# A change to a kernel

A Trainium2 kernel in Tile for eight cores. Each change is traced through the code before it is run; then its result is given, and at the end why.

## The inputs

From the reference program:

~~~python
kernel_name = 'mk_decoder_preln_d1_seqx_r4_25435a'
~~~

The reference program's inputs, by name, type and shape, before any split over the cores:

~~~text
x: bfloat16 [8, 512, 256]
ctx_1024: bfloat16 [8, 64, 256]
L0_attn_Wq: bfloat16 [256, 256]
L0_attn_bq: bfloat16 [256]
L0_attn_Wk: bfloat16 [256, 256]
L0_attn_bk: bfloat16 [256]
L0_attn_Wv: bfloat16 [256, 256]
L0_attn_bv: bfloat16 [256]
L0_attn_Wo: bfloat16 [256, 256]
L0_xattn_ln_gamma: bfloat16 [256]
L0_xattn_ln_beta: bfloat16 [256]
L0_xattn_w_q: bfloat16 [256, 1024]
L0_xattn_w_kv: bfloat16 [256, 2048]
L0_xattn_w_out: bfloat16 [1024, 256]
L0_xattn_b_out: bfloat16 [256]
L0_xattn_gate: bfloat16 [1]
L0_ffn_proj: bfloat16 [256, 16]
L0_ffn_C1: bfloat16 [16, 128]
L0_ffn_Win1: bfloat16 [257, 128]
L0_ffn_Wout1: bfloat16 [1024, 128]
L0_ffn_C2: bfloat16 [16, 128]
L0_ffn_Win2: bfloat16 [1025, 128]
L0_ffn_Wout2: bfloat16 [256, 128]
~~~

## The kernel

This version passes the check below. Lines that stand in the diff are not repeated here, as marked.

~~~python
import numpy as np
import ml_dtypes
import concourse.bass as bass
import concourse.tile as tile
from concourse import mybir
from concourse.kernels.custom_comms.mesh import tile_mesh_allgather_device
BF = mybir.dt.bfloat16
F32 = mybir.dt.float32
AF = mybir.ActivationFunctionType
OP = mybir.AluOpType
AX = mybir.AxisListType
def input_shard_spec():
    b = ("core_a", "core_b", "hbm")
    return {"x": (b, None, None), "ctx_1024": (b, None, None)}
# ... lines 15 to 39 stand in the diff
    V, S, G, T, SP = nc.vector, nc.scalar, nc.gpsimd, nc.tensor, nc.sync
    x_in = ins["x"]
    out = outs[0]
    cb_np, cf_np = _consts()
    cb_d = nc.inline_tensor(cb_np, name="cb_c")
    cf_d = nc.inline_tensor(cf_np, name="cf_c")
    from contextlib import ExitStack
# ... lines 47 to 140 stand in the diff
            for i, s in enumerate(src):
                V.bn_stats(st[:, i, :], s)
                V.bn_aggr(mv[:, i, :], st[:, i, :])
            lr = wp.tile([128, n], F32, name=name + "lr")
            r = wp.tile([128, n], F32, name=name + "r")
# ... lines 146 to 342 stand in the diff
            mv = wp.tile([128, 2], F32, name="gmv")
            V.bn_stats(st[:], lg[:])
            V.bn_aggr(mv[:], st[:])
            lr = wp.tile([128, 1], F32, name="glr")
            rh = wp.tile([128, 1], F32, name="grh")
            S.activation(lr[:], mv[:, 1:2], AF.Ln, bias=epsc(1e-5))
            S.activation(rh[:], lr[:], AF.Exp, scale=-0.5, bias=epsc(float(-np.log(2.0))))
            so = wp.tile([128, 16], F32, name="so")
            tmp = wp.tile([128, 16], F32, name="gtmp")
            V.max(so[:, 0:8], lg[:])
            V.match_replace(tmp[:], so[:, 0:8], lg[:], -3.0e38)
            V.max(so[:, 8:16], tmp[:])
            zz = wp.tile([128, 32], F32, name="zz")
            zu = wp.tile([128, 16], F32, name="zu")
            V.tensor_scalar(zz[:, 0:16], so[:], so[:, 0:1], rh[:], op0=OP.subtract, op1=OP.mult)
            V.tensor_scalar(zu[:], lg[:], so[:, 0:1], rh[:], op0=OP.subtract, op1=OP.mult)
            V.tensor_tensor(zz[:, 16:32], zz[:, 0:16], zz[:, 0:16], op=OP.mult)
            cs = wp.tile([128, 32], F32, name="cs")
            V.tensor_tensor_scan(cs[:], m32, zz[:], 0.0, op0=OP.mult, op1=OP.add)
            mean = wp.tile([128, 16], F32, name="mean")
            V.tensor_tensor(mean[:], cs[:, 0:16], invk, op=OP.mult)
            t = wp.tile([128, 16], F32, name="gt")
            V.tensor_tensor(t[:], cs[:, 0:16], mean[:], op=OP.mult)
            V.scalar_tensor_tensor(t[:], t[:], 1.0, cs[:, 16:32], op0=OP.add, op1=OP.subtract)
            dl = wp.tile([128, 16], F32, name="dl")
            V.scalar_tensor_tensor(dl[:], t[:], 0.0, invk, op0=OP.max, op1=OP.mult)
            dc = wp.tile([128, 16], F32, name="dc")
# ... lines 370 to 376 stand in the diff
            cnt = wp.tile([128, 1], F32, name="cnt")
            V.scalar_tensor_tensor(t[:], w[:], 0.0, dl[:], op0=OP.add, op1=OP.is_le, accum_out=cnt[:])
            tau = wp.tile([128, 16], F32, name="tau")
            V.tensor_tensor(tau[:], mean[:], sq[:], op=OP.subtract)
# ... lines 381 to 428 stand in the diff
~~~

## The check

Each version is built for the chip and then run in the instruction-level simulator with its race detector on. The run must end, and the outputs must be finite and agree with the reference within bounds. A version can fail by a data race, a semaphore race, a deadlock, NaN or inf, wrong values, a read of memory that it has not written, or a refusal by the build. The simulator fills memory that was never written with NaN and refuses most reads of bytes that still belong to an earlier tile. Tile gives a tile its slot at its first write; tiles of one tag take their slots in the order in which the code first writes them, while other ready work may be reordered; a deadlock over slots is found when the kernel is built. The race detector takes semaphore waits and drains, with what follows from them, as order. Queue order serves between TensorE's matmuls and transposes, except in the row-tile case below; on another engine it does not order a compute instruction's write after an earlier compute instruction's read, whatever the distance. It also counts as data races, when nothing orders them, two engines on one PSUM bank and 32-partition quadrant, reads included; two matmuls from different row tiles of one tiling mode into one bank and quadrant; and two Pool instructions in which different Q7 cores both read or both write the same 16 partitions, the cores being counted from each operand's start partition. A wait on an engine's compute instruction covers its earlier compute instructions. Most reads of SBUF or PSUM bytes last written under another tensor's name are refused, padding included.

## Change 1, to the kernel above

~~~diff
--- before.py
+++ after.py
@@ -15,25 +15,23 @@
 def _consts():
     bf = ml_dtypes.bfloat16
     ident = np.eye(128, dtype=np.float32)
-    blk = np.zeros((128, 2), np.float32)
-    blk[:64, 0] = 1.0
-    blk[64:, 1] = 1.0
+    blk = np.zeros((128, 8, 16), np.float32)
+    for hp in range(8):
+        blk[:64, hp, 2 * hp] = 1.0
+        blk[64:, hp, 2 * hp + 1] = 1.0
     sel = np.zeros((128, 8, 128), np.float32)
     for h in range(16):
         sel[h, h // 2, (h % 2) * 64 : (h % 2) * 64 + 64] = 1.0
-    cb = np.concatenate([ident, blk, sel.reshape(128, 1024)], axis=1).astype(bf)
+    cb = np.concatenate([ident, blk.reshape(128, 128), sel.reshape(128, 1024)], axis=1).astype(bf)
     invk = np.tile(1.0 / np.arange(1, 17, dtype=np.float32), (128, 1))
     kv = np.tile(np.arange(1, 17, dtype=np.float32), (128, 1))
     m32 = np.ones((128, 32), np.float32)
     m32[:, 0] = 0.0
     m32[:, 16] = 0.0
-    aug = np.zeros((128, 4), np.float32)
-    for j in range(4):
-        aug[32 * j + 16, 0] = 1.0
-        aug[32 * j + 17, 1] = 1.0
-        aug[32 * j + 16, 2] = -4.0e9
-        aug[32 * j + 17, 3] = -4.0e9
-    cf = np.concatenate([invk, kv, m32, aug], axis=1).astype(np.float32)
+    msk = np.ones((128, 2), np.float32)
+    msk[127, 0] = 0.0
+    msk[0, 1] = 0.0
+    cf = np.concatenate([invk, kv, m32, msk], axis=1).astype(np.float32)
     return cb, cf
 def kernel(tc, ins, outs):
     nc = tc.nc
@@ -47,94 +45,107 @@
     with ExitStack() as es:
         cp = es.enter_context(tc.tile_pool(name="const", bufs=1))
         wp = es.enter_context(tc.tile_pool(name="work", bufs=2))
-        ps = es.enter_context(tc.tile_pool(name="ps", bufs=3, space=bass.MemoryType.PSUM))
-        pm = es.enter_context(tc.tile_pool(name="pm", bufs=2, space=bass.MemoryType.PSUM))
+        ps = es.enter_context(tc.tile_pool(name="ps", bufs=2, space=bass.MemoryType.PSUM))
+        px_ = es.enter_context(tc.tile_pool(name="px", bufs=1, space=bass.MemoryType.PSUM))
+        pm = es.enter_context(tc.tile_pool(name="pm", bufs=1, space=bass.MemoryType.PSUM))
+        mt = pm.tile([128, 2, 256], F32, name="mt")
+        pvt = pm.tile([128, 3, 8, 17], F32, name="pvt")
         def const(shape, dt, name):
             return cp.tile(shape, dt, name=name)
         def slot():
             return ps.tile([128, 1024], F32, name="slot")
-        def misc(shape, dt=F32):
-            return pm.tile(shape, dt, name="misc")
+        def xslot(shape=(128, 1024), dt=F32):
+            return px_.tile(list(shape), dt, name="xslot")
+        turn = [0]
+        def misc(shape, dt=F32, k=None):
+            if k is None:
+                k = turn[0] = 1 - turn[0]
+            v = mt[:, k, :]
+            if dt == BF:
+                v = v.bitcast(BF)
+            n = int(np.prod(shape[1:]))
+            v = v[0 : shape[0], 0:n]
+            if len(shape) == 3:
+                v = v.rearrange("p (a b) -> p a b", a=shape[1])
+            return v
+        S.preload_act_table_set("natural_log_exp_and_others")
         x_sb = const([128, 4, 256], BF, "x_sb")
         xv = x_in[0].rearrange("(i p) e -> p i e", p=128)
-        cb = const([128, 128 + 2 + 1024], BF, "cb")
-        cf = const([128, 68], F32, "cf")
+        cb = const([128, 128 + 128 + 1024], BF, "cb")
+        cf = const([128, 66], F32, "cf")
         wqk = const([128, 2, 2, 256], BF, "wqk")
         rows = const([128, 128], BF, "rows")
-        G.memset(rows[:], 0.0)
-        SP.dma_start(out=x_sb[:, 0:2, :], in_=xv[:, 0:2, :])
-        S.dma_start(out=wqk[:, 0], in_=ins["L0_attn_Wq"].rearrange("(a p) e -> p a e", p=128))
-        SP.dma_start(out=x_sb[:, 2:4, :], in_=xv[:, 2:4, :])
-        S.dma_start(out=wqk[:, 1], in_=ins["L0_attn_Wk"].rearrange("(a p) e -> p a e", p=128))
-        G.dma_start(out=cb[:, 0:130], in_=cb_d[:, 0:130])
-        G.dma_start(out=cf[:], in_=cf_d[:, :])
+        rows2 = const([128, 128], BF, "rows2")
         wv = const([128, 2, 256], BF, "wv")
         wo = const([128, 2, 256], BF, "wo")
         bvb = const([128, 256], BF, "bvb")
+        ctx = const([64, 256], BF, "ctx")
+        wkv = const([128, 2, 2048], BF, "wkv")
+        wxq = const([128, 2, 1024], BF, "wxq")
+        wxo = const([128, 8, 256], BF, "wxo")
+        gb = const([128, 257], BF, "gb")
+        proj = const([128, 2, 16], BF, "proj")
+        c12 = const([16, 2, 128], BF, "c12")
+        win1 = const([128, 2, 128], BF, "win1")
+        wout1 = const([128, 8, 128], BF, "wout1")
+        win2 = const([128, 8, 128], BF, "win2")
+        wout2 = const([128, 2, 128], BF, "wout2")
+        wqkT = const([128, 2, 2, 16, 32], BF, "wqkT")
+        Vs = const([128, 4, 16, 17], BF, "Vs")
+        kvbd = const([128, 2, 8, 128], BF, "kvbd")
+        def two(n):
+            return ins[n].rearrange("(a p) e -> p a e", p=128)
+        V.memset(rows[:], 0.0)
+        V.memset(wqkT[:], 0.0)
+        V.memset(rows2[:], 0.0)
+        V.memset(Vs[:, :, :, 16:17], 1.0)
         rv = rows.rearrange("p (j d) -> p j d", j=4)
-        SP.dma_start(out=rv[0:4, :, 0:16], in_=ins["L0_attn_bq"].rearrange("(g j d) -> g j d", g=4, j=4))
-        SP.dma_start(out=rv[4:8, :, 0:16], in_=ins["L0_attn_bk"].rearrange("(g j d) -> g j d", g=4, j=4))
-        SP.dma_start(out=rows[8:10, :], in_=ins["L0_xattn_ln_gamma"].rearrange("(a p) -> a p", a=2))
-        SP.dma_start(out=rows[10:12, :], in_=ins["L0_xattn_ln_beta"].rearrange("(a p) -> a p", a=2))
-        SP.dma_start(out=rows[12:13, :], in_=ins["L0_ffn_Win1"][256:257, :])
-        SP.dma_start(out=rows[13:14, :], in_=ins["L0_ffn_Win2"][1024:1025, :])
-        S.dma_start(out=wv[:], in_=ins["L0_attn_Wv"].rearrange("(a p) e -> p a e", p=128))
+        SP.dma_start(out=x_sb[:, 0:2, :], in_=xv[:, 0:2, :])
+        G.dma_start(out=cb[:, 0:128], in_=cb_d[:, 0:128])
+        SP.dma_start(out=x_sb[:, 2:4, :], in_=xv[:, 2:4, :])
+        SP.dma_start(out=wqk[:, 1], in_=two("L0_attn_Wk"))
+        SP.dma_start(out=wqk[:, 0], in_=two("L0_attn_Wq"))
+        G.dma_start(out=rv[0:4, :, 0:16], in_=ins["L0_attn_bq"].rearrange("(g j d) -> g j d", g=4, j=4))
+        G.dma_start(out=rv[4:8, :, 0:16], in_=ins["L0_attn_bk"].rearrange("(g j d) -> g j d", g=4, j=4))
+        SP.dma_start(out=wv[:], in_=two("L0_attn_Wv"))
         G.dma_start(out=bvb[:], in_=ins["L0_attn_bv"][:].unsqueeze(0).broadcast_to([128, 256]))
-        S.dma_start(out=wo[:], in_=ins["L0_attn_Wo"].rearrange("(a p) e -> p a e", p=128))
-        ctx = const([64, 256], BF, "ctx")
+        G.dma_start(out=cf[:], in_=cf_d[:, :])
+        SP.dma_start(out=wo[:], in_=two("L0_attn_Wo"))
         SP.dma_start(out=ctx[:], in_=ins["ctx_1024"][0])
-        wkv = const([128, 2, 2048], BF, "wkv")
-        SP.dma_start(out=wkv[:], in_=ins["L0_xattn_w_kv"].rearrange("(a p) e -> p a e", p=128))
-        wxq = const([128, 2, 1024], BF, "wxq")
-        SP.dma_start(out=wxq[:], in_=ins["L0_xattn_w_q"].rearrange("(a p) e -> p a e", p=128))
-        wxo = const([128, 8, 256], BF, "wxo")
-        SP.dma_start(out=wxo[:], in_=ins["L0_xattn_w_out"].rearrange("(a p) e -> p a e", p=128))
-        gb = const([128, 257], BF, "gb")
+        SP.dma_start(out=wkv[:], in_=two("L0_xattn_w_kv"))
+        SP.dma_start(out=wxq[:], in_=two("L0_xattn_w_q"))
+        SP.dma_start(out=wxo[:], in_=two("L0_xattn_w_out"))
+        G.memset(kvbd[:, 0], 0.0)
+        G.memset(kvbd[:, 1], 0.0)
+        G.dma_start(out=rows2[0:2, :], in_=ins["L0_xattn_ln_gamma"].rearrange("(a p) -> a p", a=2))
+        G.dma_start(out=rows2[2:4, :], in_=ins["L0_xattn_ln_beta"].rearrange("(a p) -> a p", a=2))
+        G.dma_start(out=rows2[4:5, :], in_=ins["L0_ffn_Win1"][256:257, :])
+        G.dma_start(out=rows2[5:6, :], in_=ins["L0_ffn_Win2"][1024:1025, :])
         G.dma_start(out=gb[:, 0:256], in_=ins["L0_xattn_b_out"][:].unsqueeze(0).broadcast_to([128, 256]))
         G.dma_start(out=gb[:, 256:257], in_=ins["L0_xattn_gate"][:].unsqueeze(0).broadcast_to([128, 1]))
-        G.dma_start(out=cb[:, 130:], in_=cb_d[:, 130:])
-        proj = const([128, 2, 16], BF, "proj")
-        G.dma_start(out=proj[:], in_=ins["L0_ffn_proj"].rearrange("(a p) e -> p a e", p=128))
-        c12 = const([128, 2, 128], BF, "c12")
-        G.memset(c12[:], 0.0)
-        G.dma_start(out=c12[0:16, 0, :], in_=ins["L0_ffn_C1"][:, :])
-        G.dma_start(out=c12[0:16, 1, :], in_=ins["L0_ffn_C2"][:, :])
-        win1 = const([128, 2, 128], BF, "win1")
+        G.dma_start(out=cb[:, 128:], in_=cb_d[:, 128:])
+        SP.dma_start(out=proj[:], in_=two("L0_ffn_proj"))
+        SP.dma_start(out=c12[:, 0, :], in_=ins["L0_ffn_C1"][:, :])
+        SP.dma_start(out=c12[:, 1, :], in_=ins["L0_ffn_C2"][:, :])
         SP.dma_start(out=win1[:], in_=ins["L0_ffn_Win1"][0:256, :].rearrange("(a p) r -> p a r", p=128))
-        wout1 = const([128, 8, 128], BF, "wout1")
-        SP.dma_start(out=wout1[:], in_=ins["L0_ffn_Wout1"].rearrange("(a p) r -> p a r", p=128))
-        win2 = const([128, 8, 128], BF, "win2")
+        SP.dma_start(out=wout1[:], in_=two("L0_ffn_Wout1"))
         SP.dma_start(out=win2[:], in_=ins["L0_ffn_Win2"][0:1024, :].rearrange("(a p) r -> p a r", p=128))
-        wout2 = const([128, 2, 128], BF, "wout2")
-        SP.dma_start(out=wout2[:], in_=ins["L0_ffn_Wout2"].rearrange("(a p) r -> p a r", p=128))
+        SP.dma_start(out=wout2[:], in_=two("L0_ffn_Wout2"))
         ident = cb[:, 0:128]
-        blk = cb[:, 128:130]
-        sel = cb[:, 130:].rearrange("p (a c) -> p a c", a=8)
+        blk = cb[:, 128:256].rearrange("p (a c) -> p a c", a=8)
+        sel = cb[:, 256:].rearrange("p (a c) -> p a c", a=8)
         invk = cf[:, 0:16]
         kvec = cf[:, 16:32]
         m32 = cf[:, 32:64]
-        aug = cf[:, 64:68]
-        wqkT = const([128, 2, 2, 16, 32], BF, "wqkT")
-        G.memset(wqkT[:], 0.0)
-        Vs = const([128, 4, 16, 17], BF, "Vs")
-        G.memset(Vs[:], 1.0)
-        kvbd = const([128, 2, 8, 128], BF, "kvbd")
-        G.memset(kvbd[:], 0.0)
-        rpad = [const([128, 128], BF, f"rpad{i}") for i in range(2)]
-        apad = [const([128, 128], BF, f"apad{i}") for i in range(2)]
-        for t in rpad + apad:
-            G.memset(t[:], 0.0)
-        S.preload_act_table_set("natural_log_exp_and_others")
-        for w in range(2):
-            for ec in range(2):
-                p = misc([128, 256], BF)
-                for fc in range(2):
-                    T.transpose(p[:, fc * 128 : fc * 128 + 128], wqk[:, w, fc, ec * 128 : ec * 128 + 128], ident)
-                S.copy(wqkT[:, w, ec, :, 0:16], p.rearrange("p (h d) -> p h d", h=16))
-        pr = misc([128, 128], BF)
-        T.transpose(pr[:], rows[:], ident)
-        cols = const([128, 14], F32, "cols")
-        S.copy(cols[:], pr[:, 0:14])
+        _eps = {}
+        def epsc(v):
+            if v not in _eps:
+                t = const([128, 1], F32, f"eps{len(_eps)}")
+                V.memset(t[:], v)
+                _eps[v] = t
+            return _eps[v][:]
+        for v in (1e-5, 1e-10, float(-np.log(2.0))):
+            epsc(v)
         def stats(src, n, name, eps, scale=1.0, lnb=0.0):
             st = wp.tile([128, n, 6], F32, name=name + "st")
             mv = wp.tile([128, n, 2], F32, name=name + "mv")
@@ -146,197 +157,213 @@
             S.activation(lr[:], mv[:, :, 1], AF.Ln, bias=epsc(eps), scale=scale)
             S.activation(r[:], lr[:], AF.Exp, scale=-0.5, bias=lnb)
             return mv, r
-        _eps = {}
-        def epsc(v):
-            if v not in _eps:
-                t = const([128, 1], F32, f"eps{len(_eps)}")
-                V.memset(t[:], v)
-                _eps[v] = t
-            return _eps[v][:]
-        for v in (1e-5, 1e-10, float(-np.log(2.0))):
-            epsc(v)
-        mv0, r0 = stats([x_sb[:, i, :] for i in range(4)], 4, "ln0", 1e-5)
         xnT = const([128, 2, 512], BF, "xnT")
-        for i in range(4):
-            xn = wp.tile([128, 256], BF, name="xn")
-            V.tensor_scalar(xn[:], x_sb[:, i, :], mv0[:, i, 0:1], r0[:, i : i + 1], op0=OP.subtract, op1=OP.mult)
-            p = misc([128, 2, 128], BF)
-            for ec in range(2):
-                T.transpose(p[:, ec, :], xn[:, ec * 128 : ec * 128 + 128], ident)
-            if i % 2 == 0:
-                S.copy(xnT[:, :, i * 128 : i * 128 + 128], p[:])
+        cols = const([128, 8], F32, "cols")
+        for h in range(2):
+            mv0, r0 = stats([x_sb[:, 2 * h + i, :] for i in range(2)], 2, "ln0", 1e-5)
+            p = misc([128, 2, 256], BF)
+            for i in range(2):
+                xn = wp.tile([128, 256], BF, name="xn")
+                V.tensor_scalar(xn[:], x_sb[:, 2 * h + i, :], mv0[:, i, 0:1], r0[:, i : i + 1], op0=OP.subtract, op1=OP.mult)
+                for ec in range(2):
+                    T.transpose(p[:, ec, i * 128 : i * 128 + 128], xn[:, ec * 128 : ec * 128 + 128], ident)
+            V.tensor_copy(xnT[:, :, h * 256 : h * 256 + 256], p[:])
+        def wT(w):
+            for ec in range(2):
+                p = misc([128, 256], BF)
+                for fc in range(2):
+                    T.transpose(p[:, fc * 128 : fc * 128 + 128], wqk[:, w, fc, ec * 128 : ec * 128 + 128], ident)
+                S.copy(wqkT[:, w, ec, :, 0:16], p.rearrange("p (h d) -> p h d", h=16))
+        wT(1)
+        pr = misc([128, 8], BF)
+        T.transpose(pr[:], rows[0:8, :], ident[0:8, 0:8])
+        V.tensor_copy(cols[:], pr[:])
+        wT(0)
+        QT = const([128, 4, 4, 128], BF, "QT")
+        KT = const([128, 4, 512], BF, "KT")
+        def kproj(g, eng):
+            p = slot() if g % 2 == 0 else xslot()
+            for ec in range(2):
+                T.matmul(p[:, 0:512], lhsT=wqkT[:, 1, ec, 4 * g : 4 * g + 4, :].rearrange("p h d -> p (h d)"), rhs=xnT[:, ec, :], start=ec == 0, stop=ec == 1)
+            if eng == 0:
+                S.activation(KT[:, g, :], p[:, 0:512], AF.Identity, bias=cols[:, 4 + g : 5 + g])
             else:
-                V.tensor_copy(xnT[:, :, i * 128 : i * 128 + 128], p[:])
-        QT = const([128, 4, 512], BF, "QT")
-        KT = const([128, 4, 512], BF, "KT")
-        for g in range(4):
-            for w, dst in ((1, KT), (0, QT)):
-                p = misc([128, 512])
-                for ec in range(2):
-                    T.matmul(p[:], lhsT=wqkT[:, w, ec, 4 * g : 4 * g + 4, :].rearrange("p h d -> p (h d)"), rhs=xnT[:, ec, :], start=ec == 0, stop=ec == 1)
-                bcol = cols[:, (4 if w else 0) + g : (4 if w else 0) + g + 1]
-                if w:
-                    S.activation(dst[:, g, :], p[:], AF.Identity, bias=bcol)
-                else:
-                    V.tensor_scalar(dst[:, g, :], p[:], bcol, None, op0=OP.add)
-                c0 = 0 if w == 0 else 511
-                c1 = 511 if w == 0 else 0
-                a0 = 0 if w == 0 else 2
-                V.tensor_scalar(dst[:, g, c0 : c0 + 1], dst[:, g, c0 : c0 + 1], aug[:, a0 : a0 + 1], None, op0=OP.add)
-                V.tensor_scalar(dst[:, g, c1 : c1 + 1], dst[:, g, c1 : c1 + 1], aug[:, a0 + 1 : a0 + 2], None, op0=OP.add)
-        def transp4(src, dst, eng):
+                V.tensor_scalar(KT[:, g, :], p[:, 0:512], cols[:, 4 + g : 5 + g], None, op0=OP.add)
+        def qproj(i):
+            p = xslot()
+            for g in range(4):
+                for ec in range(2):
+                    T.matmul(p[:, g * 128 : g * 128 + 128], lhsT=wqkT[:, 0, ec, 4 * g : 4 * g + 4, :].rearrange("p h d -> p (h d)"), rhs=xnT[:, ec, i * 128 : i * 128 + 128], start=ec == 0, stop=ec == 1)
+            V.tensor_tensor(QT[:, i], p[:, 0:512].rearrange("p (g q) -> p g q", g=4), cols[:, 0:4].unsqueeze(2).broadcast_to([128, 4, 128]), op=OP.add)
+        kproj(0, 0)
+        qproj(0)
+        kproj(1, 1)
+        def transp4(src, dst):
             p = misc([128, 2, 256], BF)
             for ec in range(2):
                 for fc in range(2):
                     T.transpose(p[:, ec, fc * 128 : fc * 128 + 128], src[:, fc, ec * 128 : ec * 128 + 128], ident)
-            eng(dst, p[:])
+            V.tensor_copy(dst, p[:])
         wvT = const([128, 2, 256], BF, "wvT")
-        transp4(wv, wvT[:], V.tensor_copy)
-        for kt in range(4):
-            p = misc([128, 256])
-            for ec in range(2):
-                T.matmul(p[:], lhsT=xnT[:, ec, kt * 128 : kt * 128 + 128], rhs=wvT[:, ec, :], start=ec == 0, stop=ec == 1)
-            V.tensor_tensor(Vs[:, kt, :, 0:16], p.rearrange("p (h d) -> p h d", h=16), bvb.rearrange("p (h d) -> p h d", h=16), op=OP.add)
+        def vproj():
+            transp4(wv, wvT[:])
+            for kt in range(4):
+                p = misc([128, 256])
+                for ec in range(2):
+                    T.matmul(p[:], lhsT=xnT[:, ec, kt * 128 : kt * 128 + 128], rhs=wvT[:, ec, :], start=ec == 0, stop=ec == 1)
+                V.tensor_tensor(Vs[:, kt, :, 0:16], p.rearrange("p (h d) -> p h d", h=16), bvb.rearrange("p (h d) -> p h d", h=16), op=OP.add)
+        atts = {}
         def sa(i):
-            att = wp.tile([128, 256], BF, name="att")
-            for g in range(4):
-                sl = [slot(), slot()]
-                for kt in range(4):
-                    for j in range(4):
-                        T.matmul(
-                            sl[j // 2][:, (j % 2) * 512 + kt * 128 : (j % 2) * 512 + kt * 128 + 128],
-                            lhsT=KT[32 * j : 32 * j + 32, g, kt * 128 : kt * 128 + 128],
-                            rhs=QT[32 * j : 32 * j + 32, g, i * 128 : i * 128 + 128],
-                            start=True, stop=True,
-                        )
-                P = wp.tile([128, 4, 4, 128], BF, name="P", bufs=3)
-                for a in range(2):
-                    S.activation(P[:, 2 * a : 2 * a + 2].rearrange("p a b c -> p (a b c)"), sl[a][:], AF.Exp, scale=0.25)
-                o = misc([128, 4, 17])
-                for j in range(4):
-                    for kt in range(4):
-                        T.matmul(o[:, j, :], lhsT=P[:, j, kt, :], rhs=Vs[:, kt, 4 * g + j, :], start=kt == 0, stop=kt == 3)
-                r = wp.tile([128, 4], F32, name="sar")
+            att = wp.tile([128, 256], BF, name="att", bufs=4)
+            atts[i] = att
+            for gp in range(2):
+                o = pvt[:, (2 * i + gp) % 3]
+                for g in (2 * gp, 2 * gp + 1):
+                    for hf in range(2):
+                        sl = slot()
+                        for kt in range(4):
+                            for j2 in range(2):
+                                j = 2 * hf + j2
+                                T.matmul(
+                                    sl[:, j2 * 512 + kt * 128 : j2 * 512 + kt * 128 + 128],
+                                    lhsT=KT[32 * j : 32 * j + 32, g, kt * 128 : kt * 128 + 128],
+                                    rhs=QT[32 * j : 32 * j + 32, i, g, :],
+                                    start=True, stop=True,
+                                )
+                        P = wp.tile([128, 2, 4, 128], BF, name="P", bufs=4)
+                        S.activation(P.rearrange("p a b c -> p (a b c)"), sl[:], AF.Exp, scale=0.25)
+                        if i == 0:
+                            G.tensor_scalar(P[:, :, 3, 0:1], P[:, :, 3, 0:1], cf[:, 64:65], None, op0=OP.mult)
+                        if i == 3:
+                            G.tensor_scalar(P[:, :, 0, 127:128], P[:, :, 0, 127:128], cf[:, 65:66], None, op0=OP.mult)
+                        for j2 in range(2):
+                            h8 = 4 * (g % 2) + 2 * hf + j2
+                            for kt in range(4):
+                                T.matmul(o[:, h8, :], lhsT=P[:, j2, kt, :], rhs=Vs[:, kt, 8 * gp + h8, :], start=kt == 0, stop=kt == 3)
+                        yield
+                r = wp.tile([128, 8], F32, name="sar")
                 V.reciprocal(r[:], o[:, :, 16])
                 V.tensor_tensor(
-                    att[:, g * 64 : g * 64 + 64].rearrange("p (j d) -> p j d", j=4),
+                    att[:, gp * 128 : gp * 128 + 128].rearrange("p (j d) -> p j d", j=8),
                     o[:, :, 0:16],
-                    r[:].unsqueeze(2).broadcast_to([128, 4, 16]),
+                    r[:].unsqueeze(2).broadcast_to([128, 8, 16]),
                     op=OP.mult,
                 )
-            return att
+            yield
         woT = const([128, 2, 256], BF, "woT")
         Gm = const([128, 2, 1024], BF, "Gm")
         U = const([128, 8, 256], BF, "U")
         wout1T = const([128, 1024], BF, "wout1T")
         wout2T = const([128, 256], BF, "wout2T")
         bt = const([128, 256], F32, "bt")
+        cols2 = const([128, 6], F32, "cols2")
         def precompute():
-            transp4(wo, woT[:], V.tensor_copy)
+            transp4(wo, woT[:])
+            ctxT = const([128, 2, 64], BF, "ctxT")
+            p = misc([128, 2, 64], BF)
+            for ec in range(2):
+                T.transpose(p[:, ec, :], ctx[:, ec * 128 : ec * 128 + 128], ident[0:64, 0:64])
+            V.tensor_copy(ctxT[:], p[:])
+            yield
+            p = xslot((128, 2, 8, 64))
+            for w in range(2):
+                for hp in range(8):
+                    for ec in range(2):
+                        T.matmul(p[:, w, hp, :], lhsT=wkv[:, ec, w * 1024 + hp * 128 : w * 1024 + hp * 128 + 128], rhs=ctxT[:, ec, :], start=ec == 0, stop=ec == 1)
+            for a in range(2):
+                V.tensor_copy(kvbd[64 * a : 64 * a + 64, :, :, 64 * a : 64 * a + 64], p[64 * a : 64 * a + 64])
+            yield
+            wxqT = const([128, 8, 256], BF, "wxqT")
+            p = xslot((128, 8, 256), BF)
+            for hp in range(8):
+                for ec in range(2):
+                    T.transpose(p[:, hp, ec * 128 : ec * 128 + 128], wxq[:, ec, hp * 128 : hp * 128 + 128], ident)
+            V.tensor_copy(wxqT[:], p[:])
+            yield
+            for ec in range(2):
+                p = xslot((128, 8, 128))
+                for hp in range(8):
+                    T.matmul(p[:, hp, :], lhsT=wxqT[:, hp, ec * 128 : ec * 128 + 128], rhs=kvbd[:, 0, hp, :], start=True, stop=True)
+                V.tensor_copy(Gm[:, ec, :], p.rearrange("p a b -> p (a b)"))
+                yield
             e2 = const([128, 1], F32, "e2")
             th = const([128, 1], F32, "th")
             S.activation(e2[:], gb[:, 256:257], AF.Exp, scale=2.0)
             V.tensor_scalar(e2[:], e2[:], 1.0, None, op0=OP.add)
             V.reciprocal(e2[:], e2[:])
             V.tensor_scalar(th[:], e2[:], -2.0, 1.0, op0=OP.mult, op1=OP.add)
-            V.tensor_scalar(bt[:], gb[:, 0:256], th[:], None, op0=OP.mult)
-            ctxT = const([128, 2, 64], BF, "ctxT")
-            p = misc([128, 2, 64], BF)
-            for ec in range(2):
-                T.transpose(p[:, ec, :], ctx[:, ec * 128 : ec * 128 + 128], ident[0:64, 0:64])
-            V.tensor_copy(ctxT[:], p[:])
-            for w in range(2):
-                p = misc([128, 8, 64])
-                for hp in range(8):
-                    for ec in range(2):
-                        T.matmul(p[:, hp, :], lhsT=wkv[:, ec, w * 1024 + hp * 128 : w * 1024 + hp * 128 + 128], rhs=ctxT[:, ec, :], start=ec == 0, stop=ec == 1)
-                for a in range(2):
-                    V.tensor_copy(kvbd[64 * a : 64 * a + 64, w, :, 64 * a : 64 * a + 64], p[64 * a : 64 * a + 64])
-            wxqT = const([128, 8, 256], BF, "wxqT")
-            for q in range(4):
-                p = misc([128, 2, 2, 128], BF)
-                for h2 in range(2):
-                    for ec in range(2):
-                        hp = 2 * q + h2
-                        T.transpose(p[:, h2, ec, :], wxq[:, ec, hp * 128 : hp * 128 + 128], ident)
-                V.tensor_copy(wxqT[:, 2 * q : 2 * q + 2, :], p.rearrange("p a b c -> p a (b c)"))
-            for ec in range(2):
-                for q in range(2):
-                    p = misc([128, 4, 128])
-                    for h4 in range(4):
-                        hp = 4 * q + h4
-                        T.matmul(p[:, h4, :], lhsT=wxqT[:, hp, ec * 128 : ec * 128 + 128], rhs=kvbd[:, 0, hp, :], start=True, stop=True)
-                    V.tensor_copy(Gm[:, ec, q * 512 : q * 512 + 512], p.rearrange("p a b -> p (a b)"))
-            for q in range(4):
-                p = misc([128, 2, 256])
-                for h2 in range(2):
-                    T.matmul(p[:, h2, :], lhsT=kvbd[:, 1, 2 * q + h2, :], rhs=wxo[:, 2 * q + h2, :], start=True, stop=True)
-                V.tensor_scalar(U[:, 2 * q : 2 * q + 2, :], p[:], th[:], None, op0=OP.mult)
+            G.tensor_scalar(bt[:], gb[:, 0:256], th[:], None, op0=OP.mult)
             for q in range(2):
-                p = misc([128, 4, 128], BF)
-                for o4 in range(4):
-                    T.transpose(p[:, o4, :], wout1[:, 4 * q + o4, :], ident)
-                V.tensor_copy(wout1T[:, q * 512 : q * 512 + 512], p.rearrange("p a b -> p (a b)"))
-            p = misc([128, 2, 128], BF)
+                p = xslot((128, 4, 256))
+                for h4 in range(4):
+                    T.matmul(p[:, h4, :], lhsT=kvbd[:, 1, 4 * q + h4, :], rhs=wxo[:, 4 * q + h4, :], start=True, stop=True)
+                V.tensor_scalar(U[:, 4 * q : 4 * q + 4, :], p[:], th[:], None, op0=OP.mult)
+                yield
+            pr = misc([128, 6], BF)
+            T.transpose(pr[:], rows2[0:6, :], ident[0:6, 0:6])
+            V.tensor_copy(cols2[:], pr[:])
+            p = xslot((128, 10, 128), BF)
+            for o8 in range(8):
+                T.transpose(p[:, o8, :], wout1[:, o8, :], ident)
             for o2 in range(2):
-                T.transpose(p[:, o2, :], wout2[:, o2, :], ident)
-            V.tensor_copy(wout2T[:], p.rearrange("p a b -> p (a b)"))
-        def ln_T(src, eps, scale, dst, name, affine):
+                T.transpose(p[:, 8 + o2, :], wout2[:, o2, :], ident)
+            V.tensor_copy(wout1T[:], p[:, 0:8, :].rearrange("p a b -> p (a b)"))
+            V.tensor_copy(wout2T[:], p[:, 8:10, :].rearrange("p a b -> p (a b)"))
+            yield
+        def ln_T(k, src, eps, scale, dst, name, affine):
             mv, r = stats([src[:]], 1, name, eps, scale)
             z = wp.tile([128, 256], BF, name=name + "z")
             V.tensor_scalar(z[:], src[:], mv[:, 0, 0:1], r[:, 0:1], op0=OP.subtract, op1=OP.mult)
-            p = misc([128, 2, 128], BF)
+            p = misc([128, 2, 128], BF, k)
             for ec in range(2):
                 T.transpose(p[:, ec, :], z[:, ec * 128 : ec * 128 + 128], ident)
             if affine:
                 for ec in range(2):
-                    V.tensor_scalar(dst[:, ec, :], p[:, ec, :], cols[:, 8 + ec : 9 + ec], cols[:, 10 + ec : 11 + ec], op0=OP.mult, op1=OP.add)
+                    V.tensor_scalar(dst[:, ec, :], p[:, ec, :], cols2[:, ec : 1 + ec], cols2[:, 2 + ec : 3 + ec], op0=OP.mult, op1=OP.add)
             else:
                 V.tensor_copy(dst[:], p[:])
+        last_act = {}
         def xa(i, att):
-            p = misc([128, 2, 128], BF)
+            p = misc([128, 2, 128], BF, i % 2)
             for fc in range(2):
                 T.transpose(p[:, fc, :], att[:, fc * 128 : fc * 128 + 128], ident)
             attT = wp.tile([128, 2, 128], BF, name="attT")
             V.tensor_copy(attT[:], p[:])
-            y = misc([128, 256])
+            y = misc([128, 256], F32, i % 2)
             for fc in range(2):
                 T.matmul(y[:], lhsT=attT[:, fc, :], rhs=woT[:, fc, :], start=fc == 0, stop=fc == 1)
             x1 = wp.tile([128, 256], F32, name="x1")
             V.tensor_tensor(x1[:], y[:], x_sb[:, i, :], op=OP.add)
             x2T = wp.tile([128, 2, 128], BF, name="x2T")
-            ln_T(x1, 1e-10, 1.0 + 1e-5, x2T, "l1", True)
+            ln_T(i % 2, x1, 1e-10, 1.0 + 1e-5, x2T, "l1", True)
             x1b = wp.tile([128, 256], F32, name="x1b")
             G.tensor_tensor(x1b[:], x1[:], bt[:], op=OP.add)
-            s = slot()
+            s = xslot()
             for hp in range(8):
                 for ec in range(2):
                     T.matmul(s[:, hp * 128 : hp * 128 + 128], lhsT=Gm[:, ec, hp * 128 : hp * 128 + 128], rhs=x2T[:, ec, :], start=ec == 0, stop=ec == 1)
             px = wp.tile([128, 8, 128], BF, name="px")
             S.activation(px.rearrange("p a b -> p (a b)"), s[:], AF.Exp, scale=0.125)
-            den = misc([128, 16])
+            den = misc([16, 128], F32, i % 2)
             for hp in range(8):
-                T.matmul(den[:, 2 * hp : 2 * hp + 2], lhsT=px[:, hp, :], rhs=blk, start=True, stop=True)
-            rp = rpad[i % 2]
-            with nc.allow_low_precision(reason="softmax weights are bf16"):
-                V.reciprocal(rp[:, 0:16], den[:])
-            pt = misc([128, 128], BF)
-            T.transpose(pt[:], rp[:], ident)
-            rT = wp.tile([128, 128], BF, name="rT")
-            V.tensor_copy(rT[:], pt[:])
-            rb = slot()
+                T.matmul(den[:], lhsT=blk[:, hp, :], rhs=px[:, hp, :], start=hp == 0, stop=hp == 7)
+            ld = wp.tile([16, 128], F32, name="ld")
+            rT = wp.tile([16, 128], BF, name="rT")
+            S.activation(ld[:], den[:], AF.Ln)
+            S.activation(rT[:], ld[:], AF.Exp, scale=-1.0)
+            rb = xslot()
             for hp in range(8):
-                T.matmul(rb[:, hp * 128 : hp * 128 + 128], lhsT=sel[:, hp, :], rhs=rT[:], start=True, stop=True)
+                T.matmul(rb[:, hp * 128 : hp * 128 + 128], lhsT=sel[0:16, hp, :], rhs=rT[:], start=True, stop=True)
             pn = wp.tile([128, 8, 128], BF, name="pn")
             V.tensor_tensor(pn.rearrange("p a b -> p (a b)"), px.rearrange("p a b -> p (a b)"), rb[:], op=OP.mult)
-            y = misc([128, 256])
+            y = misc([128, 256], F32, i % 2)
             for hp in range(8):
                 T.matmul(y[:], lhsT=pn[:, hp, :], rhs=U[:, hp, :], start=hp == 0, stop=hp == 7)
             x2 = wp.tile([128, 256], F32, name="x2", bufs=4)
             V.tensor_tensor(x2[:], y[:], x1b[:], op=OP.add)
             xfT = wp.tile([128, 2, 128], BF, name="xfT", bufs=4)
-            ln_T(x2, 1e-5, 1.0, xfT, "l2", False)
-            lg = misc([128, 16])
+            ln_T(i % 2, x2, 1e-5, 1.0, xfT, "l2", False)
+            lg = misc([128, 16], F32, i % 2)
             for ec in range(2):
                 T.matmul(lg[:], lhsT=xfT[:, ec, :], rhs=proj[:, ec, :], start=ec == 0, stop=ec == 1)
             st = wp.tile([128, 6], F32, name="gst")
@@ -370,7 +397,7 @@
             V.tensor_scalar(dc[:], dl[:], 1e-18, None, op0=OP.max)
             S.activation(dc[:], dc[:], AF.Ln)
             sq = wp.tile([128, 16], F32, name="sq")
-            S.activation(sq[:], dc[:], AF.Exp, scale=0.5)
+            last_act[i] = S.activation(sq[:], dc[:], AF.Exp, scale=0.5)
             w = wp.tile([128, 16], F32, name="gw")
             V.tensor_tensor(w[:], mean[:], zz[:, 0:16], op=OP.subtract)
             V.tensor_tensor(w[:], w[:], w[:], op=OP.mult)
@@ -381,48 +408,58 @@
             ts = wp.tile([128, 1], F32, name="ts")
             V.scalar_tensor_tensor(w[:], kvec, cnt[:], tau[:], op0=OP.is_equal, op1=OP.mult, accum_out=ts[:])
             V.tensor_scalar(zu[:], zu[:], ts[:], 0.0, op0=OP.subtract, op1=OP.max)
-            ap = apad[i % 2]
-            V.tensor_tensor(ap[:, 0:16], zu[:], zu[:], op=OP.mult)
-            pt = misc([128, 128], BF)
+            ap = wp.tile([128, 16], BF, name="ap")
+            V.tensor_tensor(ap[:], zu[:], zu[:], op=OP.mult)
+            pt = misc([16, 128], BF, i % 2)
             T.transpose(pt[:], ap[:], ident)
-            aT = wp.tile([128, 128], BF, name="aT")
+            aT = wp.tile([16, 128], BF, name="aT")
             V.tensor_copy(aT[:], pt[:])
-            g12 = misc([128, 2, 128])
+            g12 = misc([128, 2, 128], F32, i % 2)
             for k in range(2):
                 T.matmul(g12[:, k, :], lhsT=c12[:, k, :], rhs=aT[:], start=True, stop=True)
             g12s = wp.tile([128, 2, 128], F32, name="g12s", bufs=4)
             V.tensor_copy(g12s[:], g12[:])
-            zw = misc([128, 128])
+            zw = misc([128, 128], F32, i % 2)
             for ec in range(2):
                 T.matmul(zw[:], lhsT=win1[:, ec, :], rhs=xfT[:, ec, :], start=ec == 0, stop=ec == 1)
             z1 = wp.tile([128, 128], BF, name="z1", bufs=4)
-            V.scalar_tensor_tensor(z1[:], zw[:], cols[:, 12:13], g12s[:, 0, :], op0=OP.add, op1=OP.mult)
+            V.scalar_tensor_tensor(z1[:], zw[:], cols2[:, 4:5], g12s[:, 0, :], op0=OP.add, op1=OP.mult)
             return x2, z1, g12s
         mine = const([128, 4, 256], BF, "mine")
         def ffn(i, x2, z1, g12s):
-            h = slot()
+            h = xslot()
             for oc in range(8):
                 T.matmul(h[:, oc * 128 : oc * 128 + 128], lhsT=wout1T[:, oc * 128 : oc * 128 + 128], rhs=z1[:], start=True, stop=True)
             hs = wp.tile([128, 8, 128], BF, name="hs")
             S.activation(hs.rearrange("p a b -> p (a b)"), h[:], AF.Gelu)
-            z2p = misc([128, 128])
+            z2p = misc([128, 128], F32, i % 2)
             for oc in range(8):
                 T.matmul(z2p[:], lhsT=win2[:, oc, :], rhs=hs[:, oc, :], start=oc == 0, stop=oc == 7)
             z2 = wp.tile([128, 128], BF, name="z2")
-            V.scalar_tensor_tensor(z2[:], z2p[:], cols[:, 13:14], g12s[:, 1, :], op0=OP.add, op1=OP.mult)
-            op = misc([128, 256])
+            V.scalar_tensor_tensor(z2[:], z2p[:], cols2[:, 5:6], g12s[:, 1, :], op0=OP.add, op1=OP.mult)
+            op = misc([128, 256], F32, i % 2)
             T.matmul(op[:], lhsT=z2[:], rhs=wout2T[:], start=True, stop=True)
             V.tensor_tensor(mine[:, i, :], op[:], x2[:], op=OP.add)
-        st = {}
-        att = sa(0)
-        precompute()
-        st[0] = xa(0, att)
+        from itertools import zip_longest
+        for _ in zip_longest(sa(0), (f() for f in (lambda: kproj(2, 1), vproj, lambda: kproj(3, 1), lambda: qproj(1))), precompute()):
+            pass
+        qproj(2)
+        qproj(3)
+        st = {0: xa(0, atts[0])}
         for i in range(1, 4):
-            att = sa(i)
-            st[i] = xa(i, att)
+            for _ in sa(i):
+                pass
+            st[i] = xa(i, atts[i])
+        every = const([128, 4, 8, 256], BF, "every")
+        with tc.issue_after(last_act[3].ins):
+            for i in range(4):
+                ffn(i, *st[i])
+        with tc.collective(replica_groups=[list(range(8))], shared_outs=[every[:, i] for i in range(4)], sems=4) as cc:
+            for i in range(4):
+                cc.remote_dma_broadcast_einops(every[:, i], mine[:, i], remote_sem=cc.sems[i], repeat="R p f -> S p R f")
+            for i in range(4):
+                cc.wait_inc(cc.sems[i], 16, acquire=[every[:, i]])
         for i in range(4):
-            ffn(i, *st[i])
-        every = const([128, 8, 1024], BF, "every")
-        tile_mesh_allgather_device(tc, every[:], mine.rearrange("p i e -> p (i e)"), "R p f -> S p R f", replica_groups=[list(range(8))])
-        for r in range(8):
-            (SP if r % 2 == 0 else S).dma_start(out=out[r].rearrange("(i p) e -> p i e", p=128), in_=every[:, r, :].rearrange("p (i e) -> p i e", i=4))
+            ov = out[:, i * 128 : i * 128 + 128, :].rearrange("r p e -> p r e")
+            SP.dma_start(out=ov[:, 0:4], in_=every[:, i, 0:4])
+            SP.dma_start(out=ov[:, 4:8], in_=every[:, i, 4:8])
~~~

### Trace

1. The hunks, in the diff's order.
 - `_consts`: `blk` becomes [128,8,16], `aug` is replaced by `msk` [128,2]; `cb` has 1280 columns, `cf` 66.
 - Pools: `ps` bufs=2, new `px` bufs=1, `pm` bufs=1 with `mt` and `pvt`; `misc` becomes a view of `mt`.
 - Loads: new order and queues; `rows2`, `c12` [16,2,128]; `Vs` is memset only in column 16; `kvbd` is zeroed in two Pool memsets.
 - Norm and projections: `kproj(g)`, `qproj(i)`, `QT` [128,4,4,128], `vproj()`.
 - `sa` becomes a generator with `pvt` thirds and Pool masks; `precompute` becomes a generator.
 - `xa`: denominators as [16,128], reciprocal through Ln/Exp, `last_act`.
 - `ffn`: `xslot` and `misc`; the driver uses `zip_longest`, then `issue_after`, a collective and eight output DMAs.

2. PSUM space. `slot` is 1024×4 = 4096 bytes, two banks, times two bufs = 4. `xslot` is at most 4096 bytes ([128,10,128] bf16 is 2560, [128,2,8,64] fp32 is 4096): 2 banks. `mt` is 2×256×4 = 2048 bytes, 1 bank. `pvt` is 3×8×17×4 = 1632 bytes, 1 bank. The sum is 8 of 8, so it fits.

3. Constant columns. `cb[:, 128:256]` holds `blk` and `cb[:, 256:]` holds `sel` with 1024 columns; 128+128+1024 = 1280 matches the tile. `cf` is 16+16+32+2 = 66, and `cf[:, 64:65]`, `cf[:, 65:66]` are the two `msk` columns. The counts agree.

4. Do the masks hit the intended score? For i=0, `P[:, :, 3, 0:1]` is query 0 against key tile 3, and `msk[127, 0] = 0.0` zeroes key 511. For i=3, `P[:, :, 0, 127:128]` is query 511 against key 0. These are the pairs the old `aug` columns drove to a large negative value: query 0 with key 511, query 511 with key 0. Pool reads SBUF only, so the operands are legal.

5. Could the score matmuls put two row tiles in one bank? j2=0 writes columns 0..511 of `sl`, the first bank; j2=1 writes 512..1023, the second. With hf=1 a fresh `slot()` takes j=2 and j=3. When a slot comes round again after a score tile, its earlier reader, the Exp activation, must have finished, and it waited for the earlier matmuls. Each row tile has its own bank.

6. Accumulation in shared banks. In `pvt` the group for h8 is kt=0..3 contiguous in the code, and the next h8 begins with start=True, which per the Trainium skill's PSUM page clears the written bits of the whole bank in the quadrants touched. A finished group keeps its data, because only bits are cleared. In sa(0) the kt=3 matmul waits on the Pool mask while the next head's start does not. A reordering there would lose a partial sum, but the pair are TensorE writes to one bank of one tensor, which Tile keeps in queue order. The same holds for the two halves of `mt`. This rests on that ordering and gives no certain fault.

7. Now the driver, run by hand: `zip_longest(sa(0), (f() for f in (lambda: kproj(2, 1), vproj, lambda: kproj(3, 1), lambda: qproj(1))), precompute())`. Each round advances `sa(0)` first, then one function, then `precompute`.
 - Round 1: `sa(0)` runs with gp=0, g=0, hf=0 up to its first `yield`; then `kproj(2, 1)`; then one part of `precompute`.
 - Round 2: `sa(0)` with g=0, hf=1; then `vproj`.
 - Round 3: `sa(0)` with g=1, hf=0; then `kproj(3, 1)`.
 - Round 4: g=1, hf=1; then `qproj(1)`.
 - Round 5: the resume forms `r` and `att` for gp=0, then g=2.

8. Are the keys and queries ready? KT[g=0] comes from `kproj(0, 0)`, g=1 from `kproj(1, 1)` and QT[0] from `qproj(0)`, all before the loop. g=2 is traced in round 1 and read in round 5; g=3 is traced in round 3 and read in round 7. Those reads follow their writers.

9. Are the values ready? Before the first `yield` the body of `sa` also holds `T.matmul(o[:, h8, :], lhsT=P[:, j2, kt, :], rhs=Vs[:, kt, 8 * gp + h8, :], ...)`. In round 1 this reads Vs heads 0 and 1, in round 2 heads 2 and 3, all 17 columns, for kt=0..3. The writers of `Vs` traced by then reduce to `V.memset(Vs[:, :, :, 16:17], 1.0)`, which covers column 16 alone. Columns 0..15 are written only by `V.tensor_tensor(Vs[:, kt, :, 0:16], ...)` in `vproj`, called in round 2 after `sa(0)` has taken its second step.

10. Can Tile mend that by reordering? Its dependencies follow the traced order: a write traced after a read is a write-after-read, so the `vproj` adds must wait for those matmuls. The old `G.memset(Vs[:], 1.0)` would have filled the bytes; it is gone. `Vs` is a `const` tile with its own slot, so no earlier writer supplies them. The first PV matmuls read 16 columns of bytes that were never written, on every schedule. Left alone, NaN would enter `o` for heads 0 to 3 and then `att`.

11. Remaining places, briefly. `kvbd` is zeroed whole by its two Pool memsets before the diagonal copies. `rows[0:8]` is memset on Vector and then filled by DMA. `cols2` takes six columns, and indices 4 and 5 are the Win rows formerly at 12 and 13. `c12` and `aT` both contract over 16 partitions. `den` is [16,128], accumulated over hp with `blk[:, hp, :]` picking rows 2hp and 2hp+1. The `xslot` ring of one never holds a tile across the next allocation: `s` ends in `px` before `rb` begins. `x2`, `xfT`, `z1` and `g12s` have four bufs for four trips. No build deadlock appears. The collective's internals are not printed.

12. Weighing. The possible reorder of step 6 is closed by queue order. The certain fault is step 9, an attention product over value columns before their projection is traced. It should be met in the simulator at the first PV matmul of sa(0), as a read of unwritten memory. The NaN label is the nearest alternative, since the fill of such bytes is NaN.

Verdict before the run: it reads memory that it has not written, or goes out of bounds (chance of passing: 4 in 100).

### Result

The version read memory that it had not written, or went out of bounds.

~~~text
concourse.bass_interp.WorkerFailure: Worker process crashed during simulation: 1 (exit code 1), 2 (exit code 1), 3 (exit code 1), 4 (exit code 1), 5 (exit code 1), 6 (exit code 1), 7 (exit code 1), 8 (exit code 1)
Worker 1 raised RuntimeError: Attempt to read data for sbuf tensor Vs_133 (id: 27) accessed memory that's partially uninitialized
(The other workers' errors are in this exception's `raised`, and on stderr.)
~~~

## Trying a fix

Step 9 found this fault: `Vs_133` in the message is the tile `Vs`, and the partly uninitialized bytes are columns 0 to 15 of heads 0 and 1, read in round 1. The repair tried here traces `vproj` before the first step of `sa(0)`.

~~~diff
--- before.py
+++ after.py
@@ -442,5 +442,5 @@
             V.tensor_tensor(mine[:, i, :], op[:], x2[:], op=OP.add)
         from itertools import zip_longest
-        for _ in zip_longest(sa(0), (f() for f in (lambda: kproj(2, 1), vproj, lambda: kproj(3, 1), lambda: qproj(1))), precompute()):
+        for _ in zip_longest((f() for f in (vproj, lambda: kproj(2, 1), lambda: kproj(3, 1), lambda: qproj(1))), sa(0), precompute()):
             pass
         qproj(2)
~~~

Round 1 now traces `vproj` before any attention product, so all 17 columns of `Vs` have writers. `kproj(2, 1)` falls in round 2 and `kproj(3, 1)` in round 3, ahead of their reads in rounds 5 and 7. No PSUM space is added. What remains is a hidden fault: the accumulation groups that share `mt` and `pvt`, or the new collective with its count of 16. That keeps the chance below certainty. Chance of passing: 76 in 100.

The patched version passed the check.

The run confirms that the early reads of `Vs` were the fault and that no second fault blocks the check; the patched version was not run on a chip. The patch cures the fault by order of tracing. It gives up little of the change: the first two score steps are no longer traced ahead of `vproj`. `vproj` comes one round earlier, `kproj(2, 1)` one round later, and `kproj(3, 1)` and `qproj(1)` keep their rounds but now precede that round's step of `sa(0)`. The generators still interleave. No other printed place needs mending.

## Why change 1 failed

Tile takes its dependencies from the traced order, so a write traced after a read waits for that read and cannot feed it. Before the change the V projection was traced before `sa` was called, which gave these reads their values. `G.memset(Vs[:], 1.0)` also filled the whole tile; alone it would have prevented only the refusal, since the early products would then have read ones in place of the values.

The result on a chip would be harmed too (not run): heads 0 to 3 of `sa(0)` would multiply by whatever SBUF held. The code's order settles this.

The trace in hindsight. The forecast of the trace was right. Step 9 decided it, with the round-by-round order of step 7. The recounts of steps 2 and 3 hold: 8 PSUM banks, 1280 and 66 constant columns. In step 8, g=1 is first read in round 3, after `kproj(1, 1)`. Step 6 rested on TensorE writes to one bank keeping queue order; the failing run stopped at `Vs` and does not test it, but the patched version keeps the same groups in `pvt` and `mt` and passed. The remark in step 10 that NaN would enter `o` was not run, because the simulator refused the read first.

To carry over. When straight-line code becomes interleaved generators and a whole-tile memset shrinks to one column, list the trace order by rounds and check for each read that the writers of all the bytes it reads, with the values it needs, are traced before it.
